# A change to a kernel

A Trainium2 kernel in Tile for eight cores. Each change is traced through the code before it is run; then its result is given, and at the end why.

## The inputs

From the reference program:

~~~python
kernel_name = 'mk_prb_d1_jaxref_r4_2107a5'
_drawn_inputs = setup_float32
def setup_float32(seed: int=0):
    np.random.seed(seed)
    _w = jnp.asarray
    def _L0_attn_setup():
        import jax, jax.numpy as jnp
        import numpy as np
        DIM = 256
        HEADS = 16
        HEAD_DIM = DIM // HEADS
        DECAY = 0.95
        EPS = 1e-05
        def _decay_mask(S, dtype):
            idx = jnp.arange(S)
            diff = (idx[:, None] - idx[None, :]).astype(jnp.float32)
            mask = jnp.where(diff >= 0, jnp.exp(diff * np.log(DECAY)), 0.0)
            return mask.astype(dtype)
        key = jax.random.key(0)
        ks = jax.random.split(key, 11)
        B, S, D = (2, 512, DIM)
        s = 1.0 / np.sqrt(D)
        inp = {'x': jax.random.normal(ks[0], (B, S, D), dtype=jnp.float32), 'Wq': jax.random.normal(ks[1], (D, D), dtype=jnp.float32) * s, 'bq': jnp.zeros((D,), jnp.float32), 'Wk': jax.random.normal(ks[2], (D, D), dtype=jnp.float32) * s, 'bk': jnp.zeros((D,), jnp.float32), 'Wv': jax.random.normal(ks[3], (D, D), dtype=jnp.float32) * s, 'bv': jnp.zeros((D,), jnp.float32), 'Wo': jax.random.normal(ks[4], (D, D), dtype=jnp.float32) * s, 'bo': jnp.zeros((D,), jnp.float32), 'gamma': jnp.ones((D,), jnp.float32), 'beta': jnp.zeros((D,), jnp.float32)}
        return inp
    _L0_attn_in = _L0_attn_setup()
    def _L0_ffn_setup():
        import jax, jax.numpy as jnp
        import numpy as np
        NUM_EXPERTS = 8
        EXPERT_CAPACITY = 2.0
        key = jax.random.key(0)
        k1, k2, k3, k4 = jax.random.split(key, 4)
        B, T, C, H, E = (4, 1024, 256, 1024, NUM_EXPERTS)
        x = jax.random.normal(k1, (B, T, C), jnp.float32)
        gate_w = jax.random.normal(k2, (C, E), jnp.float32) * 0.02
        w1 = jax.random.normal(k3, (E, C, H), jnp.float32) * 0.02
        w2 = jax.random.normal(k4, (E, H, C), jnp.float32) * 0.02
        return {'x': x, 'gate_w': gate_w, 'w1': w1, 'w2': w2}
    _L0_ffn_in = _L0_ffn_setup()
    _d = {'L0_attn_x': _L0_attn_in['x'], 'L0_attn_Wq': _L0_attn_in['Wq'], 'L0_attn_bq': _L0_attn_in['bq'], 'L0_attn_Wk': _L0_attn_in['Wk'], 'L0_attn_bk': _L0_attn_in['bk'], 'L0_attn_Wv': _L0_attn_in['Wv'], 'L0_attn_bv': _L0_attn_in['bv'], 'L0_attn_Wo': _L0_attn_in['Wo'], 'L0_attn_bo': _L0_attn_in['bo'], 'L0_attn_gamma': _L0_attn_in['gamma'], 'L0_attn_beta': _L0_attn_in['beta'], 'L0_ffn_gate_w': _L0_ffn_in['gate_w'], 'L0_ffn_w1': _L0_ffn_in['w1'], 'L0_ffn_w2': _L0_ffn_in['w2']}
    _x0 = _d['L0_attn_x']
    _d['L0_attn_x'] = jax.random.normal(jax.random.fold_in(jax.random.key(0), 1), (32, 512, 256), dtype=_x0.dtype)
    del _x0
    return _d
def setup_float32(seed=0):
    import zlib
    import numpy as np
    out = dict(_drawn_inputs(seed))
    spreads = {'L0_attn_bq': (0.0, 0.1),
     'L0_attn_bk': (0.0, 0.1),
     'L0_attn_bv': (0.0, 0.1),
     'L0_attn_bo': (0.0, 0.8),
     'L0_attn_gamma': (1.0, 0.2),
     'L0_attn_beta': (0.0, 0.1)}
    factors = {'L0_ffn_gate_w': 3.37, 'L0_ffn_w1': 2.975, 'L0_ffn_w2': 2.904}
    for name, (base, spread) in spreads.items():
        noise = np.random.default_rng([zlib.crc32(name.encode()), seed]).standard_normal(out[name].shape)
        drawn = base * np.exp(spread * noise) if base else spread * noise
        out[name] = jnp.asarray(drawn.astype(out[name].dtype))
    for name, factor in factors.items():
        out[name] = (out[name] * factor).astype(out[name].dtype)
    return out
def setup_inputs():
    return {k: jnp.asarray(v).astype(jnp.bfloat16) for k, v in setup_float32(0).items()}
~~~

## The kernel

This version passes the check below.

~~~python
import numpy as np
import concourse.bass as bass
from concourse import mybir
from concourse.libnrt import (
    PhysicalAddress,
    get_dma_mask_from_physical,
    logical_to_physical_core_id,
)
FP32 = mybir.dt.float32
BF16 = mybir.dt.bfloat16
FP16 = mybir.dt.float16
U16 = mybir.dt.uint16
U32 = mybir.dt.uint32
I32 = mybir.dt.int32
ALU = mybir.AluOpType
ACTF = mybir.ActivationFunctionType
AX = mybir.AxisListType
B = 4
S = 512
D = 256
E = 8
HID = 1024
DECAY = 0.95
EPS = 1e-5
def input_shard_spec():
    return {"L0_attn_x": (("core_a", "core_b", "hbm"), None, None)}
def _constants():
    k = np.arange(128)
    cols = {}
    cols["ident"] = np.eye(128)
    j, i = k[:, None], k[None, :]
    cols["tri"] = np.where(i >= j, DECAY ** (-(j + 1.0)), 0.0)
    blk = (j // 16 == i // 16).astype(np.float64)
    cols["bd"] = blk
    cols["grp"] = blk / 16.0
    cols["l16"] = (j % 16 == i % 16).astype(np.float64)
    cols["gq"] = np.broadcast_to(DECAY ** (i + 1.0), (128, 128))
    cols["rm"] = 2.0 * (j // 16 == np.arange(8)[None, :])
    cols["even"] = ((k // 16) % 2 == 0).astype(np.float64)[:, None]
    cols["odd"] = ((k // 16) % 2 == 1).astype(np.float64)[:, None]
    cols["gk"] = (DECAY ** (127.0 - k))[:, None]
    cols["gj"] = (DECAY ** (-(k + 1.0)))[:, None]
    cols["seg"] = np.where(k % 64 >= 32, 256.0, 0.0)[:, None]
    cols["mhalf"] = np.full((128, 16), -0.5)
    offs, parts, n = {}, [], 0
    for name, a in cols.items():
        offs[name] = (n, n + a.shape[1])
        n += a.shape[1]
        parts.append(a)
    return np.ascontiguousarray(np.concatenate(parts, axis=1).astype(np.float32)), offs
def kernel(tc, ins, outs):
    nc = tc.nc
    out = outs[0]
    x = ins["L0_attn_x"]
    mm = nc.tensor.matmul
    V, A, G, T = nc.vector, nc.scalar, nc.gpsimd, nc.tensor
    table, offs = _constants()
    const_dram = nc.inline_tensor(table, name="kconst")
    from contextlib import ExitStack
    with ExitStack() as es:
        one = es.enter_context(tc.sbuf_pool(name="one", bufs=1))
        wk = es.enter_context(tc.sbuf_pool(name="wk", bufs=2))
        ps = es.enter_context(tc.psum_pool(name="ps", bufs=1))
        dr = es.enter_context(tc.tile_pool(name="dr", bufs=1, space=bass.MemoryType.DRAM))
        recv = dr.tile([B, 7, S, D], BF16, name="recv")
        SCAT = [8, 8, 4, 4]
        NACC = [2, 2, 1, 1]
        accs = [[dr.tile([S, D], FP32, name=f"acc{b}{n}") for n in range(NACC[b])] for b in range(B)]
        cc = es.enter_context(tc.collective(replica_groups=[list(range(8))], shared_outs=[recv[:]], sems=7))
        xs = []
        for b in range(B):
            t = one.tile([128, 4, D], BF16, name=f"x{b}")
            nc.sync.dma_start(out=t[:], in_=x[b].rearrange("(c p) d -> p c d", p=128))
            xs.append(t)
        gate = one.tile([128, 2, E], BF16, name="gate")
        nc.sync.dma_start(out=gate[:], in_=ins["L0_ffn_gate_w"].rearrange("(k p) e -> p k e", p=128))
        cst = one.tile([128, table.shape[1]], FP32, name="cst")
        nc.sync.dma_start(out=cst[:], in_=const_dram[:])
        def C(name):
            lo, hi = offs[name]
            return cst[:, lo:hi]
        wq = one.tile([128, 2, D], BF16, name="wq")
        wkv = one.tile([128, 2, 2, D], BF16, name="wkv")
        wo = one.tile([128, 2, D], BF16, name="wo")
        nc.sync.dma_start(out=wq[:], in_=ins["L0_attn_Wq"].rearrange("(k p) d -> p k d", p=128))
        nc.sync.dma_start(out=wkv[:, :, 0, :], in_=ins["L0_attn_Wk"].rearrange("(k p) d -> p k d", p=128))
        nc.sync.dma_start(out=wkv[:, :, 1, :], in_=ins["L0_attn_Wv"].rearrange("(k p) d -> p k d", p=128))
        nc.sync.dma_start(out=wo[:], in_=ins["L0_attn_Wo"].rearrange("(k p) d -> p k d", p=128))
        vec_b = one.tile([128, 5, 2], BF16, name="vec_b")
        for n, key in enumerate(("bq", "bk", "bo", "gamma", "beta")):
            nc.sync.dma_start(out=vec_b[:, n, :], in_=ins["L0_attn_" + key].rearrange("(h p) -> p h", p=128))
        vec = one.tile([128, 5, 2], FP32, name="vec")
        bkv = one.tile([128, 2, D], BF16, name="bkv")
        nc.sync.dma_start(out=bkv[:, 0, :], in_=ins["L0_attn_bk"][:].partition_broadcast(128))
        nc.sync.dma_start(out=bkv[:, 1, :], in_=ins["L0_attn_bv"][:].partition_broadcast(128))
        w1 = one.tile([128, E, 2, HID], BF16, name="w1")
        w2 = one.tile([128, E, 8, D], BF16, name="w2")
        for e in range(E):
            nc.sync.dma_start(out=w1[:, e], in_=ins["L0_ffn_w1"][e].rearrange("(k p) h -> p k h", p=128))
            nc.sync.dma_start(out=w2[:, e], in_=ins["L0_ffn_w2"][e].rearrange("(k p) d -> p k d", p=128))
        zero = wk.tile([128, 4, D], FP32, name="base", bufs=3)
        G.memset(zero[:], 0.0)
        for b in range(B):
            if NACC[b] < 2:
                continue
            nc.sync.dma_start(out=accs[b][1].rearrange("(c p) d -> p c d", p=128), in_=zero[:])
        idb = one.tile([128, 128], BF16, name="idb")
        G.memset(idb[:], 1.0)
        G.affine_select(idb[:], idb[:], [[1, 128]], ALU.is_equal, 0.0, base=0, channel_multiplier=-1)
        warm = one.tile([128, 1], FP32, name="warm")
        V.memset(warm[:], 1.0)
        A.activation(warm[:], warm[:], ACTF.Sqrt)
        eps = one.tile([128, 1], FP32, name="eps")
        V.memset(eps[:], EPS)
        l16 = one.tile([128, 128], FP16, name="l16")
        G.tensor_copy(l16[:], C("l16"))
        tok = one.tile([128, 512], FP16, name="tok")
        G.iota(tok[:], [[1, 512]], base=0, channel_multiplier=0, allow_small_or_imprecise_dtypes=True)
        onesb = one.tile([128, 128], BF16, name="onesb")
        V.memset(onesb[:], 1.0)
        bkm = one.tile([128, 2, 2], FP32, name="bkm")
        bkg = one.tile([128, D], FP32, name="bkg")
        vp_bufs = []
        for n in range(8):
            t = one.tile([128, 8, 3, 16], BF16, name=f"vp{n}")
            G.memset(t[:], 0.0)
            vp_bufs.append(t)
        def mmtile(shape, dt=FP32, tag="mm", bufs=4, name="mmt"):
            return ps.tile(shape, dt, tag=tag, name=name, bufs=bufs)
        st = one.tile([128, 2, 2, B, 6], FP32, name="st")
        mv = one.tile([128, 2, 2, B, 2], FP32, name="mv")
        mvf = mv[:].rearrange("p h s b t -> p (h s b) t")
        sd = one.tile([128, 2, 2, B], FP32, name="sd")
        rstd4 = one.tile([128, 2, 2, B], FP32, name="rstd")
        rstd = rstd4[:].rearrange("p h s b -> p (h s b)")
        nt = one.tile([128, 2, 2, B], FP32, name="nt")
        gp = ps.tile([128, 16, E], FP32, name="gp", tag="o", bufs=2)
        xnT = [None] * B
        xTs = [None] * B
        def raw_transpose(b):
            tp = mmtile([128, 2, S], BF16)
            for k in range(2):
                for c in range(4):
                    T.transpose(tp[:, k, c * 128:(c + 1) * 128], xs[b][:, c, k * 128:(k + 1) * 128], idb[:])
            xT = wk.tile([128, 2, S], BF16, name="ynT")
            A.copy(xT[:], tp[:])
            xTs[b] = xT
        def gates(b):
            for c in range(4):
                sl = (c % 2) * 8 + (c // 2) * 4 + b
                for k in range(2):
                    mm(gp[:, sl, :], xTs[b][:, k, c * 128:(c + 1) * 128], gate[:, k, :], start=k == 0, stop=k == 1)
        def stats(b):
            for c in range(4):
                V.bn_stats(st[:, c % 2, c // 2, b, :], xs[b][:, c, :])
            for c in range(4):
                V.bn_aggr(mv[:, c % 2, c // 2, b, :], st[:, c % 2, c // 2, b, :])
        def rstds(bs):
            r0, n0, v0 = rstd4[:, :, :, bs], nt[:, :, :, bs], mv[:, :, :, bs, 1]
            A.activation(sd[:, :, :, bs], v0, ACTF.Sqrt, bias=eps[:])
            yield
            V.reciprocal(r0, sd[:, :, :, bs])
            V.tensor_tensor(n0, r0, r0, ALU.mult)
            V.scalar_tensor_tensor(n0, v0, EPS, n0, ALU.add, ALU.mult)
            V.tensor_scalar(n0, n0, -0.5, 1.5, ALU.mult, ALU.add)
            V.tensor_tensor(r0, r0, n0, ALU.mult)
            yield
        xns = [None] * B
        def center(b):
            xns[b] = one.tile([128, 4, D], BF16, name=f"xn{b}")
            for c in range(4):
                sl = (c % 2) * 8 + (c // 2) * 4 + b
                V.tensor_scalar(xns[b][:, c, :], xs[b][:, c, :], mvf[:, sl, 0:1], rstd[:, sl:sl + 1],
                                ALU.subtract, ALU.mult)
                yield
        def normalize(b):
            tp2 = mmtile([128, 2, S], BF16, name="tp")
            for k in range(2):
                for c in range(4):
                    T.transpose(tp2[:, k, c * 128:(c + 1) * 128], xns[b][:, c, k * 128:(k + 1) * 128], idb[:])
            t = one.tile([128, S, 2], BF16, name=f"xnT{b}")
            A.copy(t[:].rearrange("p s k -> p k s"), tp2[:])
            xnT[b] = t
        def run(g):
            for _ in g:
                pass
        gsum = one.tile([128, E], FP32, name="gsum")
        ET = mybir.EngineType
        with tc.manual_schedule(engines={ET.PE, ET.DVE, ET.Activation}):
            raw_transpose(0)
            stats(0)
            g0 = rstds(slice(0, 1))
            next(g0)
            raw_transpose(1)
            gates(0)
            stats(1)
            next(g0)
            raw_transpose(2)
            gates(1)
            run(center(0))
            normalize(0)
            stats(2)
            raw_transpose(3)
            gates(2)
            stats(3)
            g1 = rstds(slice(1, 4))
            next(g1)
            gs_ps = mmtile([128, E], tag="o", bufs=2)
            gates(3)
            for k in range(2):
                mm(gs_ps[:], onesb[:], gate[:, k, :], start=k == 0, stop=k == 1)
            A.activation(warm[:], warm[:], ACTF.Exp)
            V.tensor_copy(vec[:], vec_b[:])
            V.tensor_scalar(bkm[:, 0, :], vec[:, 1, :], C("even"), None, ALU.mult)
            V.tensor_scalar(bkm[:, 1, :], vec[:, 1, :], C("odd"), None, ALU.mult)
            V.tensor_scalar(bkg[:], bkv[:, 0, :], C("gk"), None, ALU.mult)
            V.tensor_copy(gsum[:], gs_ps[:])
            next(g1)
        def bc(ap, n):
            return ap.unsqueeze(2).to_broadcast([128, 16, n])
        t1 = one.tile([128, 16, E], FP32, name="t1")
        t2 = one.tile([128, 16, E], FP32, name="t2")
        p = one.tile([128, 16, E], FP32, name="p")
        sm = one.tile([128, 16], FP32, name="sm")
        mean = one.tile([128, 16], FP32, name="mean")
        V.tensor_copy(mean[:], mvf[:, :, 0])
        V.tensor_tensor(t1[:], bc(mean[:], E), gsum[:].unsqueeze(1).to_broadcast([128, 16, E]), ALU.mult)
        V.tensor_tensor(t2[:], gp[:], t1[:], ALU.subtract)
        V.tensor_tensor(t1[:], t2[:], bc(rstd, E), ALU.mult)
        V.tensor_reduce(sm[:], t1[:], axis=AX.X, op=ALU.max)
        V.tensor_tensor(t2[:], t1[:], bc(sm[:], E), ALU.subtract)
        A.activation(t1[:], t2[:], ACTF.Exp)
        A.activation(warm[:], t1[:, 0, 0:1], ACTF.Gelu)
        sm2 = one.tile([128, 16], FP32, name="sm2")
        V.tensor_reduce(sm2[:], t1[:], axis=AX.X, op=ALU.add)
        rc = one.tile([128, 16], FP32, name="rc")
        V.reciprocal(rc[:], sm2[:])
        V.tensor_tensor(p[:], t1[:], bc(rc[:], E), ALU.mult)
        gq4 = C("gq").unsqueeze(1).to_broadcast([128, 4, 128])
        tri4 = C("tri").unsqueeze(1).to_broadcast([128, 4, 128])
        bd2 = C("bd").unsqueeze(1).to_broadcast([128, 2, 128])
        count = [0]
        heads = [None] * B
        def after(inst, earlier, sync):
            kind = mybir.DependencyClass.Sync if sync else mybir.DependencyClass.NoSync
            tc.add_manual_dep(inst.ins, earlier.ins.name,
                              mybir.DependencyInfo(kind, mybir.DependencyReason.DATA), reason="group of array tiles")
        def together(group, ready):
            for inst in ready:
                after(group[0], inst, True)
            for a, b in zip(group, group[1:]):
                after(b, a, False)
        def project(b, light):
            xt = xnT[b]
            q = wk.tile([128, 2, S], BF16, name="q")
            ke = wk.tile([128, 2, S], BF16, name="ke")
            ko = wk.tile([128, 2, S], BF16, name="ko")
            for h in range(2):
                t = mmtile([128, S], name="qk")
                for k in range(2):
                    mm(t[:], wq[:, k, h * 128:(h + 1) * 128], xt[:, :, k], start=k == 0, stop=k == 1)
                V.scalar_tensor_tensor(
                    q[:, h, :].rearrange("p (c i) -> p c i", c=4),
                    t[:].rearrange("p (c i) -> p c i", c=4),
                    vec[:, 0, h:h + 1], gq4, ALU.add, ALU.mult)
                yield
                t = mmtile([128, S], name="qk")
                for k in range(2):
                    mm(t[:], wkv[:, k, 0, h * 128:(h + 1) * 128], xt[:, :, k], start=k == 0, stop=k == 1)
                A.activation(ke[:, h, :], t[:], ACTF.Identity, bias=bkm[:, 0, h:h + 1], scale=C("even"))
                A.activation(ko[:, h, :], t[:], ACTF.Identity, bias=bkm[:, 1, h:h + 1], scale=C("odd"))
            vps, states = [], [None]
            def rows(c):
                cs = slice(c * 128, (c + 1) * 128)
                t = mmtile([128, 2, D], name="kvn")
                lo = 0 if c < 3 else 1
                for k in range(2):
                    mm(t[:, lo:, :], xt[:, cs, k], wkv[:, k, lo:, :], start=k == 0, stop=k == 1 and not light)
                if light:
                    mm(t[:, lo:, :], onesb[0:1, :], bkv[0:1, lo:, :], start=False, stop=True)
                vp = vp_bufs[count[0] % 8]
                count[0] += 1
                vps.append(vp)
                kn = wk.tile([128, D], BF16, name="kn", bufs=3) if c < 3 else None
                if light:
                    A.copy(vp[:, :, 0::2, :], t[:, 1, :].rearrange("p (g t e) -> p g t e", t=2, e=16))
                    if c < 3:
                        A.activation(kn[:], t[:, 0, :], ACTF.Copy, scale=C("gk"))
                else:
                    V.tensor_tensor(
                        vp[:, :, 0::2, :],
                        t[:, 1, :].rearrange("p (g t e) -> p g t e", t=2, e=16),
                        bkv[:, 1, :].rearrange("p (g t e) -> p g t e", t=2, e=16),
                        ALU.add)
                    yield
                    if c < 3:
                        V.scalar_tensor_tensor(kn[:], t[:, 0, :], C("gk"), bkg[:], ALU.mult, ALU.add)
                        yield
                return kn
            def state(c, kn):
                kv = mmtile([128, 2, 128], name="kv")
                for h in range(2):
                    mm(kv[:, h, :], kn[:, h * 128:(h + 1) * 128],
                       vps[c][:, h * 4:h * 4 + 4, 0::2, :], start=True, stop=True)
                new = wk.tile([128, 2, 128], BF16, name="sbd", bufs=6)
                if c == 0:
                    V.tensor_tensor(new[:], kv[:], bd2, ALU.mult)
                    yield
                else:
                    tmp = wk.tile([128, 2, 128], FP32, name="kvm")
                    V.tensor_tensor(tmp[:], kv[:], bd2, ALU.mult)
                    yield
                    V.scalar_tensor_tensor(new[:], states[c][:], float(DECAY ** 128), tmp[:], ALU.mult, ALU.add)
                    yield
                states.append(new)
            nxt = yield from rows(0)
            for c in range(3):
                cur, nxt = nxt, (yield from rows(c + 1))
                yield from state(c, cur)
            heads[b] = (q, ke, ko, vps, states)
        outs_T = [None] * B
        bases = [None] * B
        def attend(b, light, between={}):
            q, ke, ko, vps, states = heads[b]
            aT = wk.tile([128, 2, S], BF16, name="aT")
            outs_T[b] = aT
            tag, nb = ("e", 2) if light else ("mm", 4)
            scored = []
            def scores(c):
                cs = slice(c * 128, (c + 1) * 128)
                sT = wk.tile([128, 4, 4, 128], BF16, name="sT", bufs=3)
                sc = [mmtile([128, 4, 128], name="sc") for _ in range(4)]
                group = []
                for n in range(4):
                    h, par = n // 2, n % 2
                    kk = ko if par else ke
                    for r in range(4):
                        rs = slice(32 * r, 32 * r + 32)
                        group.append(mm(sc[r][:, n, :], kk[rs, h, cs], q[rs, h, cs], start=True, stop=True))
                together(group, scored)
                scored.clear()
                masked = []
                for r in range(4):
                    if not light:
                        scored.append(V.tensor_tensor(sT[:, r], sc[r][:], tri4, ALU.mult))
                        masked.append(scored[-1])
                    else:
                        scored.append(A.activation(sT[:, r], sc[r][:], ACTF.Copy, scale=C("gj")))
                        masked.append(G.affine_select(sT[:, r], sT[:, r], [[0, 4], [1, 128]], ALU.is_ge, 0.0,
                                                      base=0, channel_multiplier=-1))
                return sT, masked
            def values(c, sT, masked):
                cs = slice(c * 128, (c + 1) * 128)
                at = mmtile([128, 2, 128], FP32, tag, nb, "at")
                group = []
                for h in range(2):
                    if c > 0:
                        for r in range(4):
                            rs = slice(32 * r, 32 * r + 32)
                            group.append(mm(at[rs, h, :], states[c][:, h, rs], q[:, h, cs], start=True, stop=False))
                    for par in range(2):
                        for r in range(4):
                            rs = slice(32 * r, 32 * r + 32)
                            w = vps[c][:, h * 4 + r, par:par + 2, :].rearrange("p t e -> p (t e)")
                            group.append(mm(at[rs, h, :], w, sT[:, r, h * 2 + par, :],
                                            start=(c == 0 and par == 0), stop=par == 1))
                together(group, masked)
                A.copy(aT[:, :, cs], at[:])
            nxt = scores(0)
            for c in range(4):
                cur, nxt = nxt, scores(c + 1) if c < 3 else None
                values(c, *cur)
                for f in between.get(c, ()):
                    f()
        def finish(b):
            aT = outs_T[b]
            mv2 = wk.tile([128, 2, 2], FP32, name="mv2")
            yts = []
            for h in range(2):
                t = mmtile([128, S], name="yt")
                for k in range(2):
                    mm(t[:], wo[:, k, h * 128:(h + 1) * 128], aT[:, k, :], start=k == 0, stop=k == 1)
                s6 = wk.tile([128, 6], FP32, name="s6")
                V.bn_stats(s6[:], t[:])
                V.bn_aggr(mv2[:, h, :], s6[:])
                ysb = wk.tile([128, S], FP32, name="ysb", bufs=2)
                A.copy(ysb[:], t[:])
                yts.append(ysb)
            me = wk.tile([128, 2, 2], FP32, name="me")
            sq = wk.tile([128, 2], FP32, name="sq")
            V.tensor_tensor(me[:, 0, :], mv2[:, :, 0], vec[:, 2, :], ALU.add)
            V.tensor_tensor(sq[:], me[:, 0, :], me[:, 0, :], ALU.mult)
            V.tensor_tensor(me[:, 1, :], mv2[:, :, 1], sq[:], ALU.add)
            gps = mmtile([128, 4])
            mm(gps[:], C("grp"), me[:].rearrange("p a b -> p (a b)"), start=True, stop=True)
            gm = wk.tile([128, 2, 2], FP32, name="gm")
            V.tensor_copy(gm[:], gps[:].rearrange("p (a b) -> p a b", a=2))
            gv = wk.tile([128, 2], FP32, name="gv")
            V.tensor_tensor(gv[:], gm[:, 0, :], gm[:, 0, :], ALU.mult)
            V.scalar_tensor_tensor(gv[:], gm[:, 1, :], EPS, gv[:], ALU.add, ALU.subtract)
            gr = wk.tile([128, 2], FP32, name="gr")
            gi = wk.tile([128, 2], I32, name="gi")
            V.tensor_scalar(gi[:], gv[:].bitcast(I32), 1, None, ALU.logical_shift_right)
            V.tensor_scalar(gr[:].bitcast(I32), gi[:], -1.0, float(0x5F3759DF), ALU.mult, ALU.add)
            for _ in range(3):
                gt = wk.tile([128, 2], FP32, name="gt")
                V.tensor_tensor(gt[:], gr[:], gr[:], ALU.mult)
                V.scalar_tensor_tensor(gt[:], gt[:], -0.5, gv[:], ALU.mult, ALU.mult)
                V.scalar_tensor_tensor(gr[:], gt[:], 1.5, gr[:], ALU.add, ALU.mult)
            ga = wk.tile([128, 2], FP32, name="ga")
            gb = wk.tile([128, 2], FP32, name="gb")
            V.tensor_tensor(ga[:], gr[:], vec[:, 3, :], ALU.mult)
            V.tensor_tensor(gb[:], vec[:, 2, :], gm[:, 0, :], ALU.subtract)
            V.tensor_tensor(gb[:], gb[:], ga[:], ALU.mult)
            V.tensor_tensor(gb[:], gb[:], vec[:, 4, :], ALU.add)
            yn = wk.tile([128, 2, S], BF16, name="ynT")
            for h in range(2):
                V.tensor_scalar(yn[:, h, :], yts[h][:], ga[:, h:h + 1], gb[:, h:h + 1], ALU.mult, ALU.add)
            base = wk.tile([128, 4, D], FP32, name="base", bufs=3)
            for j in range(2):
                ob = ps.tile([128, 2, D], FP32, name="ob", tag="o", bufs=2)
                for n in range(4):
                    c, h = 2 * j + n // 2, n % 2
                    mm(ob[:, n // 2, h * 128:(h + 1) * 128], yn[:, h, c * 128:(c + 1) * 128], idb[:],
                       start=n == 0, stop=n == 3, skip_group_check=True)
                V.tensor_tensor(base[:, 2 * j:2 * j + 2, :], ob[:], xs[b][:, 2 * j:2 * j + 2, :], ALU.add)
            if SCAT[b]:
                nc.sync.dma_start(out=accs[b][0].rearrange("(c p) d -> p c d", p=128), in_=base[:])
            bases[b] = base
        att = [project(0, True), center(1), center(2), center(3)]
        def step():
            while att:
                try:
                    next(att[0])
                    return
                except StopIteration:
                    att.pop(0)
        pt_ps = mmtile([64, 2, 128], tag="o", bufs=2)
        pf = p[:].rearrange("p (h s) e -> p h (s e)", h=2)
        for hf in range(2):
            T.transpose(pt_ps[:, hf, :], pf[:, hf, :], C("ident"))
        work = [one.tile([64, 256], FP32, name=f"work{n}") for n in range(3)]
        vals = one.tile([64, 16, 8], FP32, name="vals")
        idxu = one.tile([64, 16, 8], U32, name="idxu")
        idxf = one.tile([64, 16, 8], FP32, name="idxf")
        with tc.manual_schedule(engines={ET.DVE}):
            cur = pt_ps[:].rearrange("p h t -> p (h t)")
            for r in range(16):
                V.max(vals[:, r, :], cur)
                step()
                if r < 15:
                    nxt = work[r % 3][:]
                    V.match_replace(nxt, vals[:, r, :], cur, -1.0)
                V.max_index(idxu[:, r, :], vals[:, r, :], cur)
                cur = nxt
            V.tensor_scalar(idxf[:], idxu[:], C("seg")[0:64], None, ALU.add)
        vf = vals[:].rearrange("p r e -> p (r e)")
        xf = idxf[:].rearrange("p r e -> p (r e)")
        vir = one.tile([64, 2, 128], FP32, name="vir")
        V.tensor_copy(vir[:, 0, :], vf[:, ::-1])
        V.tensor_copy(vir[:, 1, :], xf[:, ::-1])
        mg = mmtile([128, 4, 64], tag="o", bufs=2)
        for n, t in enumerate((vf, xf, vir[:, 0, :], vir[:, 1, :])):
            T.transpose(mg[:, n, :], t, C("ident")[0:64, 0:64])
        ms = one.tile([128, 4, 64], FP32, name="ms")
        V.tensor_copy(ms[:], mg[:])
        va, ia, vb, ib = ms[:, 0, 0:32], ms[:, 1, 0:32], ms[:, 2, 32:64], ms[:, 3, 32:64]
        pv = one.tile([128, 32], FP32, name="pv")
        ix = one.tile([128, 32], FP32, name="ix")
        sel = one.tile([128, 32], FP32, name="sel")
        dif = one.tile([128, 32], FP32, name="dif")
        V.tensor_tensor(sel[:], va, vb, ALU.is_ge)
        V.tensor_tensor(dif[:], ia, ib, ALU.subtract)
        V.tensor_tensor(dif[:], dif[:], sel[:], ALU.mult)
        V.tensor_tensor(ix[:], dif[:], ib, ALU.add)
        V.tensor_tensor(pv[:], va, vb, ALU.max)
        ixu = one.tile([128, 32], U32, name="ixu")
        rr = one.tile([128, 32, 8], FP16, name="rr")
        iw_ps = mmtile([128, 32, 8], tag="o", bufs=2)
        iw = one.tile([128, 32, 8], U16, name="iw")
        for lo, hi in ((0, 8), (8, 32)):
            n = hi - lo
            V.tensor_tensor(
                rr[:, lo:hi, :],
                ix[:, lo:hi].unsqueeze(2).to_broadcast([128, n, 8]),
                C("rm").unsqueeze(1).to_broadcast([128, n, 8]),
                ALU.mult,
            )
            mm(iw_ps[:, lo:hi, :].rearrange("p a b -> p (a b)"), l16[:],
               rr[:, lo:hi, :].rearrange("p a b -> p (a b)"), start=True, stop=True)
            V.tensor_copy(iw[:, lo:hi, :], iw_ps[:, lo:hi, :])
        V.tensor_copy(ixu[:], ix[:])
        outb = [None] * B
        pieces = {0: [(0, 0, 4)], 1: [(1, 0, 4)], 2: [(2, 0, 4)], 3: [(3 + c, c, c + 1) for c in range(4)]}
        out_r = out.rearrange("(c b) t d -> c b t d", b=B)
        def send(b):
            for arm in tc.SwitchCoreId([mybir.EngineType.Pool, mybir.EngineType.SP], n=256):
                rank = arm.logical % 8
                base = arm.logical - rank
                phys = [logical_to_physical_core_id(base + r, arm.node_id_4, trn_type="TRN2") for r in range(8)]
                if rank == 0:
                    if b == 0:
                        cc.wait_entry_barrier(synchronizes=[recv[:]])
                    inc = sum(bin(get_dma_mask_from_physical(phys[r], phys[0])).count("1") for r in range(1, 8))
                    todo = pieces[b] + [None]
                    for i, own in enumerate(todo):
                        if own:
                            _, c0, c1 = own
                            nc.sync.dma_start(
                                out=out_r[0, b, c0 * 128:c1 * 128, :].rearrange("(c p) d -> p c d", p=128),
                                in_=outb[b][:, c0:c1, :])
                        if i:
                            n, c0, c1 = todo[i - 1]
                            src = recv[b, :, c0 * 128:c1 * 128, :]
                            cc.wait_inc(cc.sems[n], inc, acquire=[src])
                            nc.sync.dma_start(out=out_r[1:8, b, c0 * 128:c1 * 128, :], in_=src)
                else:
                    pa = PhysicalAddress.from_phys(phys[0], node_id=arm.node_id_4)
                    mask = get_dma_mask_from_physical(phys[rank], phys[0])
                    for n, c0, c1 in pieces[b]:
                        cc.remote_dma(
                            recv[b, rank - 1, c0 * 128:c1 * 128, :].rearrange("(c p) d -> p c d", p=128),
                            outb[b][:, c0:c1, :],
                            remote_sem=cc.sems[n],
                            pid=pa.pnc, routing_id=pa.rid, dma_engine_mask=mask)
        gathered = []
        RB = 7
        def gather(n):
            for _ in range(n):
                be = len(gathered)
                if be == B * E:
                    return
                xin = wk.tile([128, 128, 2], BF16, name="xin", bufs=16)
                G.indirect_copy(xin[:], xnT[be // E][:], iw[:, be, :], i_know_this_is_slow=True)
                gathered.append(xin)
        def experts(b):
            last = b == B - 1
            xins = gathered[b * E:b * E + E]
            hTs, ys = {}, {}
            scat = SCAT[b]
            def up(e):
                hT = wk.tile([128, 8, 128], BF16, name="hT", bufs=3)
                for half in range(2):
                    hp = ps.tile([128, 4, 128], FP32, name="hp", tag="e", bufs=2)
                    for c in range(4):
                        hc = half * 4 + c
                        for k in range(2):
                            mm(hp[:, c, :], w1[:, e, k, hc * 128:(hc + 1) * 128], xins[e][:, :, k], start=k == 0, stop=k == 1)
                    A.activation(hT[:, half * 4:half * 4 + 4, :], hp[:], ACTF.Gelu)
                hTs[e] = hT
            def down(e):
                yp = ps.tile([128, D], FP32, name="yp", tag="e", bufs=2)
                for hc in range(8):
                    mm(yp[:], hTs[e][:, hc, :], w2[:, e, hc, :], start=hc == 0, stop=hc == 7)
                be = b * E + e
                y = wk.tile([128, D], BF16, name="y", bufs=12)
                if e < scat:
                    A.activation(y[:], yp[:], ACTF.Copy, scale=pv[:, be:be + 1])
                    G.indirect_dma_start(
                        out=accs[b][e % NACC[b]][:, :], out_offset=bass.IndirectOffsetOnAxis(ap=ixu[:, be:be + 1], axis=0),
                        in_=y[:], in_offset=None, compute_op=ALU.add)
                else:
                    A.copy(y[:], yp[:])
                ys[e] = y
            pts = {}
            obs = []
            def spread(e):
                be = b * E + e
                pt = wk.tile([128, S], BF16, name="pt", bufs=4)
                V.tensor_scalar(pt[:], tok[:], ix[:, be:be + 1], pv[:, be:be + 1], ALU.is_equal, ALU.mult)
                pts[e] = pt
            def combine(e):
                if not obs:
                    obs.extend(ps.tile([128, 2, D], FP32, name="ob", tag="o", bufs=2) for _ in range(2))
                spread(e)
                for c in range(4):
                    mm(obs[c // 2][:, c % 2, :], pts[e][:, c * 128:(c + 1) * 128], ys[e][:],
                       start=e == scat and c % 2 == 0, stop=e == E - 1 and c % 2 == 1, skip_group_check=True)
            def read_back():
                t = [wk.tile([128, 4, D], FP32, name="base", bufs=3) for _ in range(NACC[b])]
                for n in range(NACC[b]):
                    (nc.scalar if last else nc.sync).dma_start(out=t[n][:], in_=accs[b][n].rearrange("(c p) d -> p c d", p=128))
                return t
            o = one.tile([128, 4, D], BF16, name=f"outb{b}")
            outb[b] = o
            back = [] if scat else [bases[b]]
            for e in range(E + 2):
                if e < E:
                    up(e)
                if 1 <= e < E + 1:
                    down(e - 1)
                    if not last:
                        gather(1)
                    if not back and (e == RB if last else e == scat):
                        back = read_back()
                        if len(back) > 1 and scat < E:
                            V.tensor_tensor(back[0][:], back[0][:], back[1][:], ALU.add)
                    if b and e == 1:
                        send(b - 1)
                if not last and scat <= e - 2:
                    combine(e - 2)
            if last:
                for e in range(scat, E):
                    spread(e)
                for c in range(4):
                    t = ps.tile([128, D], FP32, name="obc", tag="o", bufs=2)
                    for e in range(scat, E):
                        mm(t[:], pts[e][:, c * 128:(c + 1) * 128], ys[e][:], start=e == scat, stop=e == E - 1)
                    V.tensor_tensor(o[:, c, :], t[:], back[0][:, c, :], ALU.add)
                send(b)
            elif scat < E:
                for j in range(2):
                    V.tensor_tensor(o[:, 2 * j:2 * j + 2, :], obs[j][:], back[0][:, 2 * j:2 * j + 2, :], ALU.add)
            elif len(back) > 1:
                V.tensor_tensor(o[:], back[0][:], back[1][:], ALU.add)
            else:
                V.tensor_copy(o[:], back[0][:])
        for g in att:
            run(g)
        with tc.manual_schedule(engines={ET.Pool}):
            attend(0, True, {2: [lambda: normalize(1)]})
            gather(8)
            run(project(1, False))
            gather(4)
            finish(0)
            attend(1, False)
            normalize(2)
            finish(1)
            experts(0)
            run(project(2, False))
            attend(2, False)
            normalize(3)
            finish(2)
            experts(1)
            run(project(3, False))
            attend(3, False)
            finish(3)
            experts(2)
            experts(3)
~~~

## The check

Each version is built for the chip and then run in the instruction-level simulator with its race detector on. The run must end, and the outputs must be finite and agree with the reference within bounds. A version can fail by a data race, a semaphore race, a deadlock, NaN or inf, wrong values, a read of memory that it has not written, or a refusal by the build. The simulator fills memory that was never written with NaN and refuses most reads of bytes that still belong to an earlier tile. Tile gives a tile its slot at its first write; tiles of one tag take their slots in the order in which the code first writes them, while other ready work may be reordered; a deadlock over slots is found when the kernel is built.

## Change 1, to the kernel above

~~~diff
--- before.py
+++ after.py
@@ -63,8 +63,8 @@
         ps = es.enter_context(tc.psum_pool(name="ps", bufs=1))
         dr = es.enter_context(tc.tile_pool(name="dr", bufs=1, space=bass.MemoryType.DRAM))
         recv = dr.tile([B, 7, S, D], BF16, name="recv")
-        SCAT = [8, 8, 4, 4]
-        NACC = [2, 2, 1, 1]
+        SCAT = [8, 8, 8, 0]
+        NACC = [2, 2, 2, 1]
         accs = [[dr.tile([S, D], FP32, name=f"acc{b}{n}") for n in range(NACC[b])] for b in range(B)]
         cc = es.enter_context(tc.collective(replica_groups=[list(range(8))], shared_outs=[recv[:]], sems=7))
         xs = []
@@ -530,7 +530,7 @@
                 be = len(gathered)
                 if be == B * E:
                     return
-                xin = wk.tile([128, 128, 2], BF16, name="xin", bufs=16)
+                xin = wk.tile([128, 128, 2], BF16, name="xin", bufs=14)
                 G.indirect_copy(xin[:], xnT[be // E][:], iw[:, be, :], i_know_this_is_slow=True)
                 gathered.append(xin)
         def experts(b):
@@ -553,7 +553,7 @@
                 for hc in range(8):
                     mm(yp[:], hTs[e][:, hc, :], w2[:, e, hc, :], start=hc == 0, stop=hc == 7)
                 be = b * E + e
-                y = wk.tile([128, D], BF16, name="y", bufs=12)
+                y = wk.tile([128, D], BF16, name="y", bufs=10)
                 if e < scat:
                     A.activation(y[:], yp[:], ACTF.Copy, scale=pv[:, be:be + 1])
                     G.indirect_dma_start(
@@ -566,7 +566,7 @@
             obs = []
             def spread(e):
                 be = b * E + e
-                pt = wk.tile([128, S], BF16, name="pt", bufs=4)
+                pt = wk.tile([128, S], BF16, name="pt", bufs=8)
                 V.tensor_scalar(pt[:], tok[:], ix[:, be:be + 1], pv[:, be:be + 1], ALU.is_equal, ALU.mult)
                 pts[e] = pt
             def combine(e):
~~~

### Trace

1. The diff, hunk by hunk.
   - `SCAT`/`NACC`: batch 2 goes from 4 scattered experts and one accumulator to 8 and two. Batch 3 goes from 4 scattered to 0. This touches `accs`, the zero fill, `finish`, `experts` and tag "base".
   - `xin`: `bufs` 16 to 14, 512 B per slot.
   - `y`: 12 to 10, 512 B per slot.
   - `pt`: 4 to 8, 1024 B per slot.

2. Batch 2, initial contents. `if NACC[b] < 2: continue` now lets b=2 through, so `accs[2][1]` gets zeros from `zero`. `finish(2)` stores `base` to `accs[2][0]`. Both are whole [512,256] stores before any scatter, so no unwritten bytes are accumulated onto.

3. Batch 2, trips. Scatters run for e=0..7 on `accs[2][e % 2]`, four per accumulator. Could two accumulating DMAs on one accumulator overlap? The Trainium skill warns that an accumulate holds nothing between its read and its write. Each `indirect_dma_start` names the same DRAM tile `accs[b][e % 2][:, :]`, so Tile records a dependency and waits. At e=8, after `down(7)`, `e == scat` calls `read_back()` for two tiles. `scat < E` is false, so the add is skipped there, and the tail `len(back) > 1` writes `o` from both. `combine` needs `8 <= e - 2` with e at most 9, so it never runs. `obs` stays empty and unused.

4. Batch 3, accumulator. `if SCAT[b]` is false, so `accs[3][0]` is never written. Is it read? `back = [] if scat else [bases[b]]` gives a nonempty list, so `not back` is false at e=7 and `read_back` is not called. No scatter runs, since `e < 0` never holds. The DRAM tile has no access at all.

5. Batch 3, result. `down` takes `A.copy(y[:], yp[:])` for all eight, unscaled. `spread(e)` puts `pv` into `pt`, so the gate is applied once. For c=0..3 the matmuls start at `e == scat` = 0 and stop at 7, then `back[0][:, c, :]` adds the residual from `base`, shape [128,256] on both sides. `obc` is 1 KiB in one bank, tag "o", two slots; each is freed by its add.

6. Slots of `pt`: e=0..7 need eight live tiles, because c=3 still reads `pts[0]`. Eight slots exist and no other batch writes the tag. With four this would lock; 8 closes it.

7. Slots of `y`: the eight tiles of batch 3 stay live to the end. The other two of ten, plus those freed as batch 2's scatters complete, let every write proceed; those scatters depend on nothing in `experts(3)`.

8. Slots of `xin`: 12 are gathered before `experts(0)`. At e=1, `up(0)` and `up(1)` precede `gather(1)`, so the 13th arrives with 11 live. At e=7, 19 gathered minus 8 used is 11; at e=8, 12. The peak is 12 of 14, even with Pool in program order.

9. Slots of "base" (3): first writes run zero, base0, base1, two for batch 0, base2, two for batch 1, base3, two for batch 2. `base3` now lives until the final adds. The two tiles of batch 2 need the other two slots, held by earlier tiles that end in `o` of batch 1 or in stored DMAs. None waits on `experts(3)`, and nothing of the tag follows. No cycle.

10. Space. Growth is 4096 − 1024 − 1024 = 2048 B. Pool "one": weights 65536 + 4096, x/xn/xnT/outb 32768, vp 6144, constants and small tiles about 17992, giving 126536. Pool "wk": base 12288, ynT 4096, q/ke/ko 12288, kn 1536, sbd 3072, kvm 2048, aT 4096, sT 12288, ysb 4096, small 256, xin 7168, hT 6144, y 5120, pt 8192, giving 82688. The total is 209224; padding small tiles to 32 B adds about 570, so about 209800 against about 212800. It fits by some 3 KiB, unless an unseen reservation exists.

11. Sends. `pieces` and `sems=7` are unchanged; `outb[3][:, c0:c1, :]` is written per c by the same V add, before `send(3)`.

12. Accuracy. Batch 3 uses a bf16 gate in `pt` for eight experts rather than four, with fp32 PSUM accumulation. That rounding is small.

13. Weighing. No certain fault appears. The riskiest new access is the long-lived `bases[3]` read in the final add, closed by the three "base" slots and `back = [] if scat else [bases[b]]`. The remaining doubt is the SBUF margin. The forecast is a pass.

Verdict before the run: it passes the check (chance of passing: 86 in 100).

### Result

The version passed the check.

## Why change 1 passed

A near version deadlocked:

~~~text
concourse.bass_interp.DeadlockException: Deadlock detected!
Tile pt_4022 (needed by I-4023, InstTensorScalarPtr from kernel.py::570) is waiting for a slot of tag 'pt' (without tag= or offset=, a tile's tag is its name) of pool 'wk' (bufs=4); all of that tag's slots are held by pt_4014, pt_4016, pt_4018, pt_4020.
Tile obc_4050 (needed by I-4051, InstMatmult from kernel.py::608) is waiting for a slot of tag 'o' of pool 'ps' (bufs=2); all of that tag's slots are held by obc_4030, obc_4040.
If the tiles on a line above must be live at the same time, raise bufs= for their tag or give some of them another tag.
[cut]
~~~

From that version to this one:

~~~diff
--- before.py
+++ after.py
@@ -531,5 +531,5 @@
                 if be == B * E:
                     return
-                xin = wk.tile([128, 128, 2], BF16, name="xin", bufs=16)
+                xin = wk.tile([128, 128, 2], BF16, name="xin", bufs=14)
                 G.indirect_copy(xin[:], xnT[be // E][:], iw[:, be, :], i_know_this_is_slow=True)
                 gathered.append(xin)
@@ -554,5 +554,5 @@
                     mm(yp[:], hTs[e][:, hc, :], w2[:, e, hc, :], start=hc == 0, stop=hc == 7)
                 be = b * E + e
-                y = wk.tile([128, D], BF16, name="y", bufs=12)
+                y = wk.tile([128, D], BF16, name="y", bufs=10)
                 if e < scat:
                     A.activation(y[:], yp[:], ACTF.Copy, scale=pv[:, be:be + 1])
@@ -567,5 +567,5 @@
             def spread(e):
                 be = b * E + e
-                pt = wk.tile([128, S], BF16, name="pt", bufs=4)
+                pt = wk.tile([128, S], BF16, name="pt", bufs=8)
                 V.tensor_scalar(pt[:], tok[:], ix[:, be:be + 1], pv[:, be:be + 1], ALU.is_equal, ALU.mult)
                 pts[e] = pt
~~~

The easiest place to break was the tail of `experts(3)`. With `SCAT[3]` at 0, `for e in range(scat, E): spread(e)` writes eight `pt` tiles before the first output chain. Each of the four chains, c = 0 to 3, then reads all eight through `pts[e][:, c * 128:(c + 1) * 128]`. `pts[0]` is last read in the chain for c = 3, and that chain cannot open until an earlier one, which reads all eight, ends and frees a slot of tag 'o' (two slots). So no tile can be released before the eighth is written. All eight must be live together, and `bufs=8` on `pt` provides that.

The near version's message shows what the line prevents. `pt_4022`, the fifth, waits while `pt_4014`, `pt_4016`, `pt_4018` and `pt_4020` hold all four slots. The first chain needs the fifth tile, and the release of the first four needs the last chain. The code writes the `obc` tiles in chain order, so the two that hold tag 'o' are the first two chains, each waiting for the fifth `pt`, and `obc_4050`, the third, waits behind them. That closes the cycle: the last chain, whose reads would release the first four `pt` tiles, cannot open.

The kernel before the change was protected by `SCAT[3] = 4`: it spread only experts 4 to 7, four tiles for four slots. The slot rule comes from the check's text and the message. After the change, batches 0 to 2 scatter all eight experts and never call `spread`, so the tag serves one batch.

The trace in hindsight. The forecast was right. Step 6 decided it: eight live `pt` tiles in eight slots, and "With four this would lock" is what the near version's message shows. The sums in step 10 recount to 126536 and 82688 bytes, 209224 together, about 209792 with padding. The doubt left there, an unseen reservation, is settled by the build accepting the kernel. Step 3 leaned on Tile ordering the scatters to one accumulator, and the pass with the race detector on agrees in the simulator. A run on a chip is not run.

To carry over. When a change widens a loop that writes every tile of a tag before several later chains each read them all, compare the trip count with `bufs=` of that tag, since none of those tiles can be released before the last chain reads it, and with fewer accumulator slots than chains that chain cannot open until an earlier one has ended.
